# A change to a kernel

A Trainium2 kernel in Tile for eight cores. Each change is traced through the code before it is run; then its result is given, and at the end why.

## The inputs

From the reference program:

~~~python
kernel_name = 'mk_flamingo_gated_d1_seqx_r4_a1161e'
~~~

The reference program's inputs, by name, type and shape, before any split over the cores:

~~~text
x: bfloat16 [4, 512, 1024]
ctx_4096: bfloat16 [4, 64, 1024]
g_xattn: bfloat16 [1]
g_ffn: bfloat16 [1]
L0_xattn_Wq: bfloat16 [1024, 4096]
L0_xattn_bq: bfloat16 [4096]
L0_xattn_Wkv: bfloat16 [1024, 2048]
L0_xattn_bkv: bfloat16 [2048]
L0_xattn_Wo: bfloat16 [4096, 1024]
L0_xattn_bo: bfloat16 [1024]
L0_ffn_w12: bfloat16 [2048, 1024]
L0_ffn_b12: bfloat16 [2048]
L0_ffn_w3: bfloat16 [1024, 1024]
L0_ffn_b3: bfloat16 [1024]
~~~

## The kernel

This version passes the check below.

~~~python
from concourse import bass, mybir
from concourse.libnrt import (
    PhysicalAddress,
    get_dma_mask_from_physical,
    logical_to_physical_core_id,
)
from concourse.masks import make_identity
P = 128
BF = mybir.dt.bfloat16
F32 = mybir.dt.float32
ACTF = mybir.ActivationFunctionType
ALU = mybir.AluOpType
AX = mybir.AxisListType
ENG = mybir.EngineType
RG = [list(range(8))]
ACT_SUMS = ((0, 0), (1, 0), (1, 1), (2, 0), (2, 1))
ALL8 = ("core_a", "core_b", "hbm")
def input_shard_spec():
    return {
        "x": (("core_a", "core_b"), None, None),
        "L0_xattn_Wq": (None, ALL8),
        "L0_xattn_bq": (ALL8,),
        "L0_xattn_Wo": (ALL8, None),
        "L0_ffn_w12": (ALL8, None),
        "L0_ffn_w3": (ALL8, None),
    }
def _target(arm, rank):
    lg = arm.logical
    phys = logical_to_physical_core_id(lg - lg % 8 + rank, arm.node_id_4, trn_type="TRN2")
    return phys, PhysicalAddress.from_phys(phys)
def _engines(mask):
    return bin(mask).count("1")
def _send(cc, arm, rank, dst, src, sem):
    phys, pa = _target(arm, rank)
    mask = get_dma_mask_from_physical(arm.pa.phys, phys)
    cc.remote_dma_fused([
        bass.RemoteDMATransfer(
            dma_engine_mask=mask,
            srcs=[src],
            dsts=[bass.Dst(dst, rid=pa.rid, pnc=pa.pnc, write_sem=sem.sem)],
            alu_op=bass.HOSTGEN_ALU_COPY,
        )
    ])
    return _engines(mask)
def kernel(tc, ins, outs):
    nc = tc.nc
    out = outs[0].rearrange("b s c -> (b s) c")
    x_in = ins["x"].rearrange("o s c -> (o s) c")
    wkv = ins["L0_xattn_Wkv"]
    bkv = ins["L0_xattn_bkv"]
    with tc.sbuf_pool(name="cst", bufs=1) as cst, tc.psum_pool(name="pb", bufs=1) as pb, \
            tc.psum_pool(name="pt", bufs=2) as pt, tc.sbuf_pool(name="wk", bufs=2) as wk:
        def tile(shape, dt, name, tag=None):
            return cst.tile(shape, dt, name=name, tag=tag or name)
        turn_of = [0]
        def bank(shape, dt):
            k = turn_of[0] % 6
            turn_of[0] += 1
            return pb.tile(shape, dt, name=f"b{k}")
        wall = [tile([P, 8, 2, P], BF, f"wall{q}") for q in range(4)]
        vall = [tile([P, 8, 512], BF, f"vall{n}") for n in range(2)]
        w12all = [tile([P, 8, 8, P], BF, f"w12all{i}") for i in range(2)]
        w3all = tile([P, 8, 8, P], BF, "w3all")
        yrecv = [tile([P, 1024], BF, f"yrecv{t}") for t in range(2)]
        xnT = [tile([P, 8, P], BF, f"xT{t}") for t in range(4)]
        PIECES = [(0, 0, P, 0, 512), (0, 0, P, 512, 512), (1, 0, 64, 0, 512), (1, 0, 64, 512, 512)] + \
            [(1, 64, 64, c, 256) for c in range(0, 1024, 256)]
        gall = tile([P, 7, 1024], BF, "gall")
        gat = [nc.dram_tensor(f"gat{i}", [7, m, n], BF)[:, :, :].rearrange("r p c -> p r c") if not u else
               gall[t0:t0 + m, :, lo:lo + n] for i, (u, t0, m, lo, n) in enumerate(PIECES)]
        shared = [t[:] for t in (*wall, *vall, *w12all, w3all, *yrecv, *xnT[2:])] + [gall[:]] + gat[0:2]
        with tc.collective(replica_groups=RG, shared_outs=shared, sems=13 + len(PIECES)) as cc, \
                tc.manual_schedule(engines={ENG.PE, ENG.DVE, ENG.Activation, ENG.Pool, ENG.SP}):
            sem = iter(cc.sems)
            s_w = [next(sem) for _ in range(4)]
            s_v = [next(sem) for _ in range(2)]
            s_w12 = [next(sem) for _ in range(2)]
            s_w3 = next(sem)
            s_y = [next(sem) for _ in range(2)]
            s_x = [next(sem) for _ in range(2)]
            s_g = [next(sem) for _ in PIECES]
            V, S = nc.vector, nc.scalar
            ctx = tile([P, 2, 1024], BF, "ctx", "ra")
            cx = ins["ctx_4096"].rearrange("b m c -> (b m) c")
            nc.sync.dma_start(out=ctx[:, 0, :], in_=cx[0:P, :])
            nc.scalar.dma_start(out=ctx[:, 1, :], in_=cx[P:2 * P, :])
            wq = [tile([P, 2, 512], BF, f"wq{q}", f"rq{q}") for q in range(4)]
            wq_in = ins["L0_xattn_Wq"].rearrange("(q j p) d -> q p j d", j=2, p=P)
            nc.scalar.dma_start(out=wq[0][:, 0, :], in_=wq_in[0, :, 0, :])
            brow = tile([6, P], BF, "brow")
            frow = tile([16, P], BF, "frow")
            nc.scalar.dma_start(out=brow[0:4, :], in_=ins["L0_xattn_bq"].rearrange("(h d) -> h d", d=P))
            S.preload_act_table(ACTF.Exp)
            spid = nc.sync.partition_id()
            nc.sync.dma_start(out=brow[4:6, :], in_=bkv.rearrange("(s c) -> s c", s=2)[:, bass.ds(spid * 128, 128)])
            wkt = tile([P, 8, P], BF, "wkt", "rk")
            for k in range(2):
                nc.sync.dma_start(out=wkt[:, 4 * k:4 * k + 4], in_=wkv[k * 512:k * 512 + 512, bass.ds(spid * 128, 128)].rearrange("(j p) d -> p j d", p=P))
            nc.sync.dma_start(out=wq[0][:, 1, :], in_=wq_in[0, :, 1, :])
            for q in range(1, 4):
                nc.sync.dma_start(out=wq[q][:], in_=wq_in[q])
            xt = [tile([P, 2, 1024], BF, f"xt{i}") for i in range(2)]
            nc.sync.dma_start(out=xt[0][:, 0, :], in_=x_in[bass.ds((1 - spid % 2) * 256, P), :])
            wvt = tile([P, 8, P], BF, "wvt", "rv")
            nc.sync.dma_start(out=wvt[:], in_=wkv[:, bass.ds(1024 + spid * 128, 128)].rearrange("(j p) d -> p j d", p=P))
            nc.sync.dma_start(out=xt[0][:, 1, :], in_=x_in[bass.ds((1 - spid % 2) * 256 + P, P), :])
            wo = [tile([P, 4, 512], BF, f"wo{i}", f"rd{i}") for i in range(2)]
            def load_wo(eng, i):
                eng.dma_start(out=wo[i][:], in_=ins["L0_xattn_Wo"][:, i * 512:(i + 1) * 512].rearrange("(h d) n -> d h n", d=P))
            load_wo(nc.sync, 0)
            zero = tile([P, 512], BF, "zero")
            V.memset(zero[:], 0.0)
            ident = tile([P, P], BF, "ident")
            make_identity(nc, ident[:])
            nc.gpsimd.dma_start(out=frow[:, :], in_=ins["L0_ffn_b12"].rearrange("(i d) -> i d", d=P))
            g2 = tile([P, 2], BF, "g2")
            nc.gpsimd.dma_start(out=g2[:, 0:1], in_=ins["g_xattn"].rearrange("(o d) -> o d", o=1).broadcast_to([P, 1]))
            nc.gpsimd.dma_start(out=g2[:, 1:2], in_=ins["g_ffn"].rearrange("(o d) -> o d", o=1).broadcast_to([P, 1]))
            mhalf = tile([P, 2], F32, "mhalf")
            V.memset(mhalf[:], -0.5)
            tg = tile([P, 2], F32, "tg")
            wsend = [tile([P, 8, 2, P], BF, f"wsend{q}", ["rb", "rc", "rd", "re"][q]) for q in range(4)]
            warm = bank([P, 512], F32)
            for _ in range(5):
                nc.tensor.matmul(warm[:], zero[:, 0:P], zero[:], start=True, stop=True)
            def pe_t(dst, src):
                nc.tensor.transpose(dst, src, ident[:])
            wq0 = tile([P, 4], F32, "wq0c")
            def wq_transpose(c):
                tp = bank([P, 4, P], BF) if c < 2 else pt.tile([P, 4, P], BF, name="t")
                for h in range(4):
                    pe_t(tp[:, h, :], wq[c // 2][:, c % 2, h * P:(h + 1) * P])
                wqT = tile([P, 4, P], BF, f"wqT{c}", f"wqT{c % 3}")
                if c == 0:
                    V.tensor_copy(wq0[:], tp[:, :, 0])
                lo = 1 if c == 0 else 0
                V.tensor_sub(wqT[:, :, lo:], tp[:, :, lo:], wq0[:].unsqueeze(2).broadcast_to([P, 4, P - lo]))
                return wqT
            ctxT = tile([P, 8, 256], BF, "ctxT", "rct")
            for t in range(2):
                tp = pt.tile([P, 8, P], BF, name="t")
                for j in range(8):
                    pe_t(tp[:, j, :], ctx[:, t, j * P:(j + 1) * P])
                V.tensor_copy(ctxT[:, 0:5, t * P:(t + 1) * P], tp[:, 0:5])
                S.copy(ctxT[:, 5:8, t * P:(t + 1) * P], tp[:, 5:8])
            kT = tile([P, 256], BF, "kT")
            vT = tile([P, 256], BF, "vT")
            def project(w):
                kp = bank([P, 256], F32)
                for j in range(8):
                    nc.tensor.matmul(kp[:], w[:, j, :], ctxT[:, j, :], start=j == 0, stop=j == 7)
                return kp
            que = [wq_transpose(0)]
            bps = bank([P, 6], BF)
            nc.tensor.transpose(bps[:], brow[:], ident[0:6, 0:6])
            bcol = tile([P, 6], F32, "bcol")
            kbias = tile([P, 1], F32, "kbias")
            fcol = tile([P, 16], F32, "fcol")
            rscale = float(1.0 / (128.0 ** 0.5))
            V.tensor_scalar_mul(kbias[:], bps[:, 4:5], rscale)
            V.tensor_copy(bcol[:], bps[:])
            V.tensor_copy(que[0][:, :, 0], bcol[:, 0:4])
            kp = project(wkt)
            S.activation(kT[:], kp[:], ACTF.Identity, bias=kbias[:], scale=rscale)
            que.append(wq_transpose(1))
            wsq = [w[:].rearrange("p (b f) j (g m) -> p f j g b m", f=2, g=2) for w in wsend]
            def absorb(c, wqT):
                for f in range(2):
                    wp = bank([P, 2, 256], F32)
                    for g in range(2):
                        nc.tensor.matmul(wp[:, g, :], wqT[:, 2 * f + g, :], kT[:], start=True, stop=True)
                    src = wp[:].rearrange("p g (b m) -> p g b m", b=4)
                    dst = wsq[c // 2][:, f, c % 2]
                    if (c, f) in ((3, 0), (7, 1)):
                        V.tensor_copy(dst, src)
                    else:
                        S.copy(dst, src)
            def send_w(q):
                n = cc.remote_dma_broadcast_einops(wall[q][:].rearrange("p r j m -> p r (j m)"), wsend[q][:].rearrange("p r j m -> p r (j m)"),
                                                   remote_sem=s_w[q], rearrange="R p S f -> S p R f")
                cc.wait_inc(s_w[q], n, acquire=[wall[q][:]])
            lnmv = tile([P, 4, 2], F32, "lnmv")
            lnrs = tile([P, 4], F32, "lnrs")
            lnst = {}
            def ln_half(t, k):
                if k == 0:
                    lnst[t] = wk.tile([P, 2, 6], F32, name="st")
                V.bn_stats(lnst[t][:, k, :], xt[t // 2][:, t % 2, k * 512:(k + 1) * 512])
            def ln_stats(t):
                ln_half(t, 0)
                ln_half(t, 1)
            def ln_aggr(t):
                V.bn_aggr(lnmv[:, t, :], lnst[t][:].rearrange("p a b -> p (a b)"))
            def ln_pow(t0, t1):
                s = slice(t0, t1)
                V.tensor_scalar_add(lnrs[:, s], lnmv[:, s, 1], 1e-5)
                nc.gpsimd.tensor_tensor(lnrs[:, s], lnrs[:, s], mhalf[:, 0:t1 - t0], ALU.pow)
            def ln_apply(t, eng=V):
                xn = wk.tile([P, 1024], BF, name="xn")
                eng.tensor_scalar(xn[:], xt[t // 2][:, t % 2, :], lnmv[:, t, 0:1], lnrs[:, t:t + 1], ALU.subtract, ALU.mult)
                V.memset(xn[:, 0:1], 1.0)
                return xn
            def flip(src, dst, split=4):
                tp = pt.tile([P, 8, P], BF, name="t")
                for j in range(8):
                    pe_t(tp[:, j, :], src[:, j * P:(j + 1) * P])
                for k in range(0, split, 4):
                    V.tensor_copy(dst[:, k:k + 4], tp[:, k:k + 4])
                if split < 8:
                    S.copy(dst[:, split:8], tp[:, split:8])
            for c in range(8):
                if c < 6:
                    que.append(wq_transpose(c + 2))
                if c == 5:
                    ln_stats(0)
                    ln_aggr(0)
                    ln_pow(0, 1)
                absorb(c, que[c])
                if c % 2:
                    send_w(c // 2)
                if c == 7:
                    load_wo(nc.gpsimd, 1)
                if c == 5:
                    vp = project(wvt)
                    S.activation(vT[:], vp[:], ACTF.Identity, bias=bcol[:, 5:6])
                if c == 2:
                    S.activation(tg[:], g2[:], ACTF.Tanh)
                if c == 6:
                    xn0 = ln_apply(0)
            gpid = nc.gpsimd.partition_id()
            nc.gpsimd.dma_start(out=xt[1][:], in_=x_in[bass.ds(gpid % 2 * 256, 256), :].rearrange("(t p) c -> p t c", p=P))
            fps = pt.tile([P, 16], BF, name="t")
            nc.tensor.transpose(fps[:], frow[:], ident[0:16, 0:16])
            S.copy(fcol[:], fps[:])
            vsend = [tile([P, 8, 512], BF, f"vsend{n}", f"rs{n}") for n in range(2)]
            def absorb_v(nh, u0, u1, dve):
                for u in range(u0, u1):
                    b, f = u // 2, u % 2
                    vp = bank([P, 512], F32)
                    for g in range(2):
                        nc.tensor.matmul(vp[g * 64:(g + 1) * 64, :], vT[:, b * 64:(b + 1) * 64],
                                         wo[nh][:, 2 * f + g, :], start=True, stop=True)
                    if u in dve:
                        V.tensor_scalar_mul(vsend[nh][:, u, :], vp[:], tg[:, 0:1])
                    else:
                        S.mul(vsend[nh][:, u, :], vp[:], tg[:, 0:1])
            def send_v(nh):
                n = cc.remote_dma_broadcast_einops(vall[nh][:], vsend[nh][:], remote_sem=s_v[nh], rearrange="R p S f -> S p R f")
                cc.wait_inc(s_v[nh], n, acquire=[vall[nh][:]])
            def share(t):
                flat = [xnT[k][:].rearrange("p j m -> p (j m)") for k in (t + 2, t)]
                for arm in tc.SwitchCoreId([ENG.Pool]):
                    k = _send(cc, arm, (arm.logical % 8) ^ 1, flat[0], flat[1], s_x[t])
                    cc.wait_inc(s_x[t], k, acquire=[xnT[t + 2][:]])
            def scores(t, nh, sp=None, js=range(8)):
                if sp is None:
                    sp = bank([P, 512], F32)
                for j in js:
                    nc.tensor.matmul(sp[:], xnT[t][:, j, :], wall[j // 2][:, nh * 4:nh * 4 + 4, j % 2, :], start=j == 0, stop=j == 7)
                return sp
            dd = {}
            def soft_a(t, nh, sp):
                if nh == 0:
                    dd[t] = (wk.tile([P, 16, 64], BF, name="a"), {}, {})
                s3 = sp[:].rearrange("p (h m) -> p h m", m=64)
                mx = wk.tile([P, 8], F32, name="mx")
                V.reduce_max(mx[:], s3, axis=AX.X, negate=True)
                e = tile([P, 8, 64], BF, f"e{t}{nh}", f"e{2 * (t % 2) + nh}")
                sm = tile([P, 8], F32, f"sm{t}{nh}", f"sm{2 * (t % 2) + nh}")
                for h in range(8):
                    acc = sm[:, h:h + 1] if (t, nh) in ACT_SUMS else None
                    S.activation(e[:, h, :], s3[:, h, :], ACTF.Exp, bias=mx[:, h:h + 1], accum_out=acc)
                dd[t][1][nh] = e
                dd[t][2][nh] = sm
            def soft_b(t):
                _, es, sm = dd[t]
                for nh in range(2):
                    if (t, nh) not in ACT_SUMS:
                        V.reduce_sum(sm[nh][:], es[nh][:], axis=AX.X)
                for nh in range(2):
                    V.reciprocal(sm[nh][:], sm[nh][:])
                for nh in range(2):
                    V.tensor_mul(dd[t][0][:, nh * 8:nh * 8 + 8], es[nh][:], sm[nh][:].unsqueeze(2).broadcast_to([P, 8, 64]))
            def turn(t):
                aT = wk.tile([P, 8, P], BF, name="aT")
                flip(dd[t][0][:].rearrange("p h m -> p (h m)"), aT, split=4 if t else 8)
                return aT
            def attend(aT, nh, rs=range(8), vp=None):
                if vp is None:
                    vp = bank([P, 512], F32)
                for r in rs:
                    nc.tensor.matmul(vp[:], aT[:, r, :], vall[nh][:, r, :], start=r == 0, stop=r == 7)
                return vp
            w12 = [tile([P, 1024], BF, f"w12{i}", f"rq{i + 2}") for i in range(2)]
            w3 = tile([P, 1024], BF, "w3", "rk")
            fs = []
            def ffn_flip(src, k, split=0):
                if not fs:
                    fs.append(tile([P, 3, 8, P], BF, "fs", "rs0"))
                flip(src, fs[0][:, k], split=split)
            def ffn_send(k, all_, sm):
                dst = fs[0][:, k]
                n = cc.remote_dma_broadcast_einops(all_[:].rearrange("p r j m -> p r (j m)"), dst.rearrange("p j m -> p (j m)"),
                                                   remote_sem=sm, repeat="R p f -> S p R f")
                cc.wait_inc(sm, n, acquire=[all_[:]])
            xb = [tile([P, 1024], F32, f"xb{t}", ["rb", "ra"][t]) for t in range(2)]
            bob = tile([P, 1024], BF, "bob")
            b3b = tile([P, 1024], BF, "b3b")
            nc.gpsimd.dma_start(out=bob[:], in_=ins["L0_xattn_bo"].rearrange("(o d) -> o d", o=1).broadcast_to([P, 1024]))
            absorb_v(0, 0, 4, (1,))
            flip(xn0, xnT[0], split=8)
            ln_half(1, 0)
            absorb_v(0, 4, 8, (5, 7))
            ln_half(1, 1)
            ln_aggr(1)
            ln_pow(1, 2)
            send_v(0)
            for i in range(2):
                nc.gpsimd.dma_start(out=w12[i][:], in_=ins["L0_ffn_w12"][i * P:(i + 1) * P, :])
            share(0)
            turn_of[0] = 0
            s00 = scores(0, 0, js=range(6))
            s01 = scores(0, 1, js=range(2))
            scores(0, 0, s00, range(6, 8))
            soft_a(0, 0, s00)
            xn1 = ln_apply(1)
            scores(0, 1, s01, range(2, 8))
            absorb_v(1, 0, 4, (0, 1))
            flip(xn1, xnT[1], split=8)
            soft_a(0, 1, s01)
            turn_of[0] = 2
            absorb_v(1, 4, 6, (5,))
            turn_of[0] = 0
            absorb_v(1, 6, 7, ())
            turn_of[0] = 4
            absorb_v(1, 7, 8, (7,))
            turn_of[0] = 5
            send_v(1)
            nc.gpsimd.dma_start(out=w3[:], in_=ins["L0_ffn_w3"][:, :])
            nc.gpsimd.dma_start(out=b3b[:], in_=ins["L0_ffn_b3"].rearrange("(o d) -> o d", o=1).broadcast_to([P, 1024]))
            share(1)
            s10 = scores(1, 0)
            turn_of[0] = 1
            s11 = scores(1, 1, js=range(2))
            ffn_flip(w12[0][:], 0)
            soft_a(1, 0, s10)
            soft_b(0)
            ffn_send(0, w12all[0], s_w12[0])
            scores(1, 1, s11, range(2, 7))
            aT0 = turn(0)
            scores(1, 1, s11, range(7, 8))
            soft_a(1, 1, s11)
            ffn_flip(w12[1][:], 1)
            ffn_send(1, w12all[1], s_w12[1])
            ysend = [tile([P, 1024], BF, f"ysend{t}", f"rq{t}") for t in range(2)]
            x1 = [tile([P, 1024], F32, f"x1{t}", ["rc", "rd"][t]) for t in range(2)]
            x2T = [tile([P, 8, P], BF, f"x2T{u}") for u in range(2)]
            def give_half(t, nh, vp):
                S.copy(ysend[t][:, nh * 512:(nh + 1) * 512], vp[:])
            def give(t):
                for arm in tc.SwitchCoreId([ENG.Pool]):
                    k = _send(cc, arm, (arm.logical % 8) ^ 1, yrecv[t][:], ysend[t][:], s_y[t])
                    cc.wait_inc(s_y[t], k, acquire=[yrecv[t][:]])
            lst = {}
            def keep_add(u, nh, vp):
                if nh == 0:
                    lst[u] = wk.tile([P, 2, 6], F32, name="st")
                s = slice(nh * 512, nh * 512 + 512)
                V.tensor_add(x1[u][:, s], vp[:], xb[u][:, s])
                V.bn_stats(lst[u][:, nh, :], x1[u][:, s])
            def keep_pow(u):
                mv = wk.tile([P, 2], F32, name="mv")
                V.bn_aggr(mv[:], lst[u][:].rearrange("p a b -> p (a b)"))
                rs = wk.tile([P, 1], F32, name="rs")
                V.tensor_scalar_add(rs[:], mv[:, 1:2], 1e-5)
                nc.gpsimd.tensor_tensor(rs[:], rs[:], mhalf[:, 0:1], ALU.pow)
                return mv, rs
            def keep_apply(u, mr):
                xn = wk.tile([P, 1024], BF, name="xn")
                V.tensor_scalar(xn[:], x1[u][:], mr[0][:, 0:1], mr[1][:], ALU.subtract, ALU.mult)
                return xn
            v = attend(aT0, 0)
            give_half(0, 0, v)
            v = attend(aT0, 1)
            give_half(0, 1, v)
            give(0)
            soft_b(1)
            s20 = scores(2, 0)
            aT1 = turn(1)
            soft_a(2, 0, s20)
            s21 = scores(2, 1)
            soft_a(2, 1, s21)
            ffn_flip(w3[:], 2)
            ffn_send(2, w3all, s_w3)
            V.tensor_scalar_mul(bob[:], bob[:], tg[:, 0:1])
            for u in range(2):
                nc.gpsimd.tensor_tensor(xb[u][:], bob[:], xt[1][:, u, :], ALU.add)
            s30 = scores(3, 0)
            soft_a(3, 0, s30)
            soft_b(2)
            s31 = scores(3, 1)
            soft_a(3, 1, s31)
            v = attend(aT1, 0)
            aT2 = turn(2)
            give_half(1, 0, v)
            v = attend(aT1, 1)
            give_half(1, 1, v)
            give(1)
            soft_b(3)
            V.tensor_add(xb[0][:], xb[0][:], yrecv[0][:])
            v20 = attend(aT2, 0)
            keep_add(0, 0, v20)
            aT3 = turn(3)
            S.preload_act_table(ACTF.Silu)
            v21 = attend(aT2, 1)
            keep_add(0, 1, v21)
            mr0 = keep_pow(0)
            pid = nc.partition_id(engines=[ENG.SP, ENG.Pool])
            v30 = attend(aT3, 0)
            n0 = keep_apply(0, mr0)
            v31 = attend(aT3, 1, range(6))
            flip(n0, x2T[0], split=8)
            attend(aT3, 1, range(6, 8), v31)
            V.tensor_add(xb[1][:], xb[1][:], yrecv[1][:])
            keep_add(1, 0, v30)
            h4 = [tile([P, 8, P], BF, f"h4{u}", ["rk", "rv"][u]) for u in range(2)]
            ot = [tile([P, 1024], BF, f"ot{u}", f"rq{u + 2}") for u in range(2)]
            def up(u, i, lo=0, n=P):
                hp = bank([P, 2, n], F32)
                for br in range(2):
                    m = br * 8 + i
                    for j in range(8):
                        nc.tensor.matmul(hp[:, br, :], w12all[m % 2][:, m // 2, j, :], x2T[u][:, j, lo:lo + n], start=j == 0, stop=j == 7)
                sl = wk.tile([P, P], BF, name="sl")
                S.activation(sl[:, 0:n], hp[:, 0, :], ACTF.Silu, bias=fcol[:, i:i + 1])
                V.scalar_tensor_tensor(h4[u][:, i, lo:lo + n], hp[:, 1, :], fcol[:, 8 + i:9 + i], sl[:, 0:n], ALU.add, ALU.mult)
            def down(u, lo, n):
                op = bank([P, 512], F32)
                for i in range(8):
                    nc.tensor.matmul(op[:, 0:n], h4[u][:, i, :], w3all[:, lo // P:(lo + n) // P, i, :], start=i == 0, stop=i == 7)
                V.scalar_tensor_tensor(ot[u][:, lo:lo + n], op[:, 0:n], tg[:, 1:2], x1[u][:, lo:lo + n], ALU.mult, ALU.add)
            def down_half(u, t0, lo, n, ops=None, js=range(8)):
                op = ops or bank([P, 512], F32)
                for i in js:
                    for k in range(2):
                        nc.tensor.matmul(op[k * 64:k * 64 + 64, 0:n], h4[u][:, i, t0:t0 + 64],
                                         w3all[:, (lo + k * n) // P:(lo + k * n + n) // P, i, :], start=i == 0, stop=i == 7)
                if 7 not in js:
                    return op
                for k in range(2):
                    r, c = slice(t0, t0 + 64), slice(lo + k * n, lo + k * n + n)
                    V.scalar_tensor_tensor(ot[u][r, c], op[k * 64:k * 64 + 64, 0:n], tg[k * 64:k * 64 + 64, 1:2], x1[u][r, c], ALU.mult, ALU.add)
            rows = out.rearrange("(r t p) c -> p r t c", t=2, p=P)
            def ship():
                for arm in tc.SwitchCoreId([ENG.Pool]):
                    r = arm.logical % 8
                    for i, (u, t0, m, lo, n) in enumerate(PIECES):
                        if r:
                            _send(cc, arm, 0, gat[i][:, r - 1, :], ot[u][t0:t0 + m, lo:lo + n], s_g[i])
                        else:
                            tot = sum(_engines(get_dma_mask_from_physical(_target(arm, rr)[0], arm.pa.phys)) for rr in range(1, 8))
                            cc.wait_inc(s_g[i], tot, acquire=[gat[i]])
            def store():
                with tc.If(pid == 0):
                    for i, (u, t0, m, lo, n) in enumerate(PIECES):
                        nc.gpsimd.dma_start(out=rows[t0:t0 + m, 0, u, lo:lo + n], in_=ot[u][t0:t0 + m, lo:lo + n])
                        nc.sync.dma_start(out=rows[t0:t0 + m, 1:8, u, lo:lo + n], in_=gat[i])
            up(0, 0)
            keep_add(1, 1, v31)
            mr1 = keep_pow(1)
            up(0, 1)
            up(0, 2)
            n1 = keep_apply(1, mr1)
            up(0, 3)
            up(0, 4)
            for u in range(2):
                V.scalar_tensor_tensor(x1[u][:], b3b[:], tg[:, 1:2], x1[u][:], ALU.mult, ALU.add)
                up(0, 5 + u)
            up(0, 7)
            flip(n1, x2T[1])
            down(0, 0, 512)
            down(0, 512, 512)
            for i in range(8):
                up(1, i, 0, 64)
            for i in range(2):
                up(1, i, 64, 64)
            down_half(1, 0, 0, 256)
            down_half(1, 0, 512, 256)
            for i in range(2, 8):
                up(1, i, 64, 64)
            d0 = down_half(1, 64, 0, 128, None, range(7))
            d1 = down_half(1, 64, 256, 128, None, range(3))
            down_half(1, 64, 0, 128, d0, range(7, 8))
            down_half(1, 64, 256, 128, d1, range(3, 8))
            down_half(1, 64, 512, 128)
            down_half(1, 64, 768, 128)
            ship()
            store()
~~~

## The check

Each version is built for the chip and then run in the instruction-level simulator with its race detector on. The run must end, and the outputs must be finite and agree with the reference within bounds. A version can fail by a data race, a semaphore race, a deadlock, NaN or inf, wrong values, a read of memory that it has not written, or a refusal by the build. The simulator fills memory that was never written with NaN and refuses most reads of bytes that still belong to an earlier tile. Tile gives a tile its slot at its first write; tiles of one tag take their slots in the order in which the code first writes them, while other ready work may be reordered; a deadlock over slots is found when the kernel is built.

## Change 1, to the kernel above

~~~diff
--- before.py
+++ after.py
@@ -30,16 +30,17 @@
     return phys, PhysicalAddress.from_phys(phys)
 def _engines(mask):
     return bin(mask).count("1")
-def _send(cc, arm, rank, dst, src, sem):
+def _send(cc, arm, rank, moves, sem):
     phys, pa = _target(arm, rank)
     mask = get_dma_mask_from_physical(arm.pa.phys, phys)
+    bits = [1 << b for b in range(32) if mask >> b & 1]
     cc.remote_dma_fused([
         bass.RemoteDMATransfer(
-            dma_engine_mask=mask,
+            dma_engine_mask=sum(bits[k::len(moves)]),
             srcs=[src],
             dsts=[bass.Dst(dst, rid=pa.rid, pnc=pa.pnc, write_sem=sem.sem)],
             alu_op=bass.HOSTGEN_ALU_COPY,
-        )
+        ) for k, (dst, src) in enumerate(moves)
     ])
     return _engines(mask)
 def kernel(tc, ins, outs):
@@ -250,7 +251,7 @@
             def share(t):
                 flat = [xnT[k][:].rearrange("p j m -> p (j m)") for k in (t + 2, t)]
                 for arm in tc.SwitchCoreId([ENG.Pool]):
-                    k = _send(cc, arm, (arm.logical % 8) ^ 1, flat[0], flat[1], s_x[t])
+                    k = _send(cc, arm, (arm.logical % 8) ^ 1, [flat], s_x[t])
                     cc.wait_inc(s_x[t], k, acquire=[xnT[t + 2][:]])
             def scores(t, nh, sp=None, js=range(8)):
                 if sp is None:
@@ -359,7 +360,7 @@
                 S.copy(ysend[t][:, nh * 512:(nh + 1) * 512], vp[:])
             def give(t):
                 for arm in tc.SwitchCoreId([ENG.Pool]):
-                    k = _send(cc, arm, (arm.logical % 8) ^ 1, yrecv[t][:], ysend[t][:], s_y[t])
+                    k = _send(cc, arm, (arm.logical % 8) ^ 1, [(yrecv[t][:], ysend[t][:])], s_y[t])
                     cc.wait_inc(s_y[t], k, acquire=[yrecv[t][:]])
             lst = {}
             def keep_add(u, nh, vp):
@@ -447,24 +448,42 @@
                                          w3all[:, (lo + k * n) // P:(lo + k * n + n) // P, i, :], start=i == 0, stop=i == 7)
                 if 7 not in js:
                     return op
+                if t0:
+                    V.scalar_tensor_tensor(otf[:, lo // 256, :], op[:, 0:n], tg[:, 1:2], x1f[:, lo // 256, :], ALU.mult, ALU.add)
+                    return
                 for k in range(2):
                     r, c = slice(t0, t0 + 64), slice(lo + k * n, lo + k * n + n)
                     V.scalar_tensor_tensor(ot[u][r, c], op[k * 64:k * 64 + 64, 0:n], tg[k * 64:k * 64 + 64, 1:2], x1[u][r, c], ALU.mult, ALU.add)
             rows = out.rearrange("(r t p) c -> p r t c", t=2, p=P)
+            x1f = tile([P, 4, P], F32, "x1f")
+            otf = tile([P, 4, P], BF, "otf")
+            def fold_rows():
+                for k in range(2):
+                    V.tensor_copy(x1f[k * 64:k * 64 + 64], x1[1][64:128, :].rearrange("p (q k c) -> p q k c", k=2, c=P)[:, :, k, :])
             def ship():
                 for arm in tc.SwitchCoreId([ENG.Pool]):
                     r = arm.logical % 8
                     for i, (u, t0, m, lo, n) in enumerate(PIECES):
                         if r:
-                            _send(cc, arm, 0, gat[i][:, r - 1, :], ot[u][t0:t0 + m, lo:lo + n], s_g[i])
+                            dst = gat[i][:, r - 1, :]
+                            if t0:
+                                moves = [(dst[:, k * P:(k + 1) * P], otf[k * 64:k * 64 + 64, lo // 256, :]) for k in range(2)]
+                            else:
+                                moves = [(dst, ot[u][t0:t0 + m, lo:lo + n])]
+                            _send(cc, arm, 0, moves, s_g[i])
                         else:
                             tot = sum(_engines(get_dma_mask_from_physical(_target(arm, rr)[0], arm.pa.phys)) for rr in range(1, 8))
                             cc.wait_inc(s_g[i], tot, acquire=[gat[i]])
             def store():
                 with tc.If(pid == 0):
                     for i, (u, t0, m, lo, n) in enumerate(PIECES):
-                        nc.gpsimd.dma_start(out=rows[t0:t0 + m, 0, u, lo:lo + n], in_=ot[u][t0:t0 + m, lo:lo + n])
+                        if not t0:
+                            nc.gpsimd.dma_start(out=rows[t0:t0 + m, 0, u, lo:lo + n], in_=ot[u][t0:t0 + m, lo:lo + n])
                         nc.sync.dma_start(out=rows[t0:t0 + m, 1:8, u, lo:lo + n], in_=gat[i])
+                        if t0 and lo % 512:
+                            for k in range(2):
+                                nc.gpsimd.dma_start(out=rows[t0:t0 + m, 0, u, lo - 256:lo + 256].rearrange("p (q k c) -> p q k c", k=2, c=P)[:, :, k, :],
+                                                    in_=otf[k * 64:k * 64 + 64, lo // 256 - 1:lo // 256 + 1, :])
             up(0, 0)
             keep_add(1, 1, v31)
             mr1 = keep_pow(1)
@@ -476,6 +495,7 @@
             for u in range(2):
                 V.scalar_tensor_tensor(x1[u][:], b3b[:], tg[:, 1:2], x1[u][:], ALU.mult, ALU.add)
                 up(0, 5 + u)
+            fold_rows()
             up(0, 7)
             flip(n1, x2T[1])
             down(0, 0, 512)
~~~

### Trace

1. The hunks in order.
 - `_send` takes `moves`, splits the set bits of `mask` by `bits[k::len(moves)]`, builds one transfer per move, and still returns `_engines(mask)`.
 - `share` passes `[flat]`, and `give` passes a one-pair list. Semaphores `s_x` and `s_y` are involved.
 - `down_half` with `t0` nonzero does one DVE op into `otf` from `op`, `tg` and `x1f`.
 - New tiles are `x1f` [128,4,128] F32 and `otf` [128,4,128] BF, each under its own tag in `cst`. `fold_rows` adds two DVE copies from `x1[1][64:128]`.
 - `ship` sends the four `t0=64` pieces as two moves each, on `s_g[3+...]`.
 - `store` skips the per-piece core-0 store for `t0=64` and adds two stores at `lo` 256 and two at `lo` 768.
 - `fold_rows()` is called after the `b3b` loop.

2. `_send` with one move: `bits[0::1]` is every set bit, so the sum equals `mask` for any mask below 2^32. `flat` is `[xnT[t+2], xnT[t]]`, and the unpacking `for k, (dst, src)` gives dst = `flat[0]` and src = `flat[1]`, the old argument order. For `give`, dst is `yrecv` and src is `ysend`. These two sends are unchanged.

3. `_send` with two moves: with a mask of 16 bits, for example, move 0 takes bits 0,2,..,14 and move 1 takes bits 1,3,..,15, which is 8 and 8. Can the receiver's count differ? Core 0 waits for `tot`, the sum of `_engines(mask)` over seven senders. The two sub-masks are disjoint and cover the mask, so both transfers together post the same number. `tot` is reached only when both moves of every sender have landed, since no engine posts for both. For seven 16-bit masks the value is 112. A mask with one bit would leave move 1 with mask 0; the lines of `get_dma_mask_from_physical` are not printed. The Trainium skill gives each core 16 DMA engines, and no printed line points to a one-bit mask. The old list form of `remote_dma_fused` already takes several transfers.

4. Shapes in `ship`: for piece 4, (1,64,64,0,256), `dst` is `gall[64:128, r-1, 0:256]`. Move 0 writes columns 0:128 from `otf[0:64, 0, :]`, and move 1 writes columns 128:256 from `otf[64:128, 0, :]`. All four sides are 64×128 BF. The last piece, lo=768, reads `otf[.., 3, :]`. Source and destination partitions differ for k=0 (0..63 to 64..127), but both take their partitions from dim 0, and these are DMAs. Each `s_g[i]` still serves one piece only, so no two waits share increments.

5. `down_half` at t0=64: the matmuls write `op[k*64:k*64+64, 0:128]` from `h4[1][:, i, 64:128]` and w3 block `(lo + k*128)//128`. Partition k*64+r, column c of `op` is therefore token row 64+r, output column lo+k*128+c. `x1f[k*64+r, q, c]` must be `x1[1][64+r, q*256+k*128+c]`. `fold_rows` rearranges 1024 as (q=4, k=2, c=128) and takes `[:, :, k, :]`, which is exactly that. For lo = 0, 256, 512, 768 the index `lo // 256` is 0, 1, 2, 3. Output, inputs and the pointer `tg[:, 1:2]` all start at partition 0 and span 128. There is one PSUM tensor input, as the Trainium skill's PSUM page requires, and the output is BF in SBUF. The operand set is legal.

6. PSUM order for d0 and d1: the calls with `range(7)` and `range(3)` return before the new branch, because `7 not in js` comes first. The finishing calls contain 7 and read `op` once. Matmuls for k=0 and k=1 lie in different quadrants, so each `start` clears only its own half by the PSUM page's zero-region rule. The read now depends on both halves, and Tile tracks those writes on the same `op` tile. No new bank is taken.

7. When is `x1[1]` final? Its writers are `keep_add(1,0)`, `keep_add(1,1)` and the u=1 trip of the `b3b` loop. `fold_rows()` stands after that loop, on the same engine, and Tile orders the read after the write. Later code only reads `x1[1]`. For k=0 the copy moves partitions 64..127 to 0..63. Each copy has a single tensor input, so the two-input quadrant hang of the VectorE page has no first instruction here. The reads at partition 64 followed by outputs at 0 involve no overlap of source and destination.

8. Who writes `otf` before it is read? The four `t0=64` calls fill q = 0..3 on all 128 partitions, and `ship()` and `store()` follow. `ot[1][64:128]` is no longer written: does anything read it? In `ship` the `t0` branch uses `otf`, and in `store` the line `if not t0:` skips it. The remaining `ot` readers use rows 0:64 of `ot[1]` and all of `ot[0]`, which are written by `down` and by the t0=0 `down_half` calls.

9. `store`: `lo % 512` is 0, 256, 0, 256 for the four pieces. At lo=256 the destination is columns 0:512, viewed as (q=2, k=2, c=128), and `[:, :, k, :]` is [64,2,128]; the source is `otf[k*64.., 0:2, :]`. At lo=768 the columns are 512:1024 and the source is `otf[.., 2:4, :]`. Every column of core 0's rows 64..127 is written once. The gathered stores cover ranks 1..7 and keep their acquire.

10. Space: the growth is 2048 + 1024 = 3072 B per partition, so the total is formed.
 - Receivers: wall 16384, vall 16384, w12all 32768, w3all 16384, yrecv 4096, xT 8192, gall 14336. Sum 108544.
 - ra 4096, rq0-3 8192, brow and frow 512, rk 2048, xt 8192, rv 2048, rd0 and rd1 8192, zero and ident 1280. Sum 143104.
 - rb..re 16384, wqT 3072, rct 4096, kT and vT 1024, rs0 and rs1 16384, e 4096, bob and b3b 4096, x2T 4096. Sum 196352.
 - Small tiles at 32 B granularity come to 448. `wk` is 2 × (64 + 3·2048 + 32 + 32 + 32 + 256) = 13120. Total 209920.
 With the new tiles it is 212992, and 208 KiB is 212992 B. The kernel fits with nothing to spare; unpadded it would be 212712. The SBUF page gives 224 − 16 = about 208 KiB usable. Any few bytes held by the builder outside these pools would tip it, and no printed line shows such a holding.

11. Weighing: addressing, counts, order and coverage close. The riskiest new access is the pair of sends from `otf` under split masks, closed by `sum(bits[k::len(moves)])` with `tot` unchanged. The one open risk is space, which sums exactly to the limit but not above it. The forecast is a pass, with a build refusal for space as the main alternative.

Verdict before the run: it passes the check (chance of passing: 60 in 100).

### Result

The version was refused by the build.

~~~text
ValueError: Not enough space for pool "wk" with 12.8125 kb per partition, max_allocated=0 in MemoryType.SB. There was 12.65625 kb per partition left
Pool allocated at kernel.py:65
~~~

## Trying a fix

The message concerns pool `wk`: it asks for 12.8125 kb per partition, 13120 B, while 12.65625 kb, 12960 B, is left. It is 160 B short. Recounting the tags confirms step 10's figures: `cst` takes 196352 + 448 = 196800 B, and 199872 B with `x1f` (2048 B) and `otf` (1024 B). Adding 12960 gives 212832, so the builder offers 160 B less than the 212992 that step 10 filled exactly; what holds them is not printed. The two new private tags set the refusal off. A repair must give back at least 160 B. `bob` occupies 2048 B, and its last readers are the Pool adds that form `xb`, long before `fold_rows` first writes `x1f`. Sharing that tag removes exactly one 2048 B slot and leaves `wk` intact.

~~~diff
--- before.py
+++ after.py
@@ -456,5 +456,5 @@
                     V.scalar_tensor_tensor(ot[u][r, c], op[k * 64:k * 64 + 64, 0:n], tg[k * 64:k * 64 + 64, 1:2], x1[u][r, c], ALU.mult, ALU.add)
             rows = out.rearrange("(r t p) c -> p r t c", t=2, p=P)
-            x1f = tile([P, 4, P], F32, "x1f")
+            x1f = tile([P, 4, P], F32, "x1f", "bob")
             otf = tile([P, 4, P], BF, "otf")
             def fold_rows():
~~~

`x1f` and `bob` are both 2048 B, so the space left for `wk` becomes 15008 B against 13120 B. The new slot dependency makes the first copy in `fold_rows` wait for the two Pool adds, whose results `keep_add` has already consumed, so no cycle arises. No remote write targets this slot. The main remaining risk is a fault that the refusal hid, in the two-move sends with split masks or their counts. Chance of passing: 83 in 100.

The patched version passed the check.

The run confirms that one shared slot is enough: with `x1f` under the tag "bob" the build fits, and the split sends and their counts pass in the same run; it was not run on a chip. The patch cures the fault for the check and keeps the whole change. It gives up the independence of `x1f` from `bob`'s last readers. `otf`, 1024 B, could also share a tag, such as "e0".

## Why change 1 failed

Without `offset=`, every tag of a `bufs=1` SBUF pool holds its own slot for as long as the pool is open, here the whole kernel, padded to 32 B, and a pool is refused when its slots do not fit in what the earlier ones leave. The Trainium skill's page on SBUF gives the usable space only as about 208 KiB. Before the change 16032 B were left for `wk`, 2912 B more than it needs; that margin protected these lines, and the two new tags took 3072 B.

On a chip. The build refuses this version, so no program exists and nothing reaches a chip.

The trace in hindsight. Step 10 went wrong in its conclusion, not its sum. It wrote "The kernel fits with nothing to spare", taking 208 KiB as an exact limit, although the SBUF page says "≈208 KiB usable". It named bytes held by the builder as what would tip the fit, yet concluded as if there were none because no printed line shows them.

Step 11 repeated the assumption with "sums exactly to the limit but not above it" and put the refusal second. Before the run, the printed code showed a total with zero margin against an approximate limit, and that supported forecasting the refusal.

Apart from one label in step 1, the deciding steps 3, 5 and 9 stand against the code: the split masks and `tot`, the column mapping of `fold_rows`, and the store coverage. The patched version leaves those lines unchanged. The label in step 1 is `s_g[3+...]`: the `t0=64` pieces are entries 4 to 7 of `PIECES`, so they use `s_g[4]` to `s_g[7]`, and no later step rests on the slip.

To carry over. When a change adds tiles under new tags and the padded sum lands on or just under the approximate 208 KiB, treat the margin as absent rather than as a fit. Check whether a slot of at least the new tile's size, whose last reader comes earlier in the code, could have held the new tile.
